# A change to a kernel

A Trainium2 kernel in Tile. Each change is traced through the code before it is run; then its result is given, and at the end why.

## The inputs

The reference program's inputs, by name, type and shape:

~~~text
x: float32 [6250, 256]
src: int32 [100000]
dst: int32 [100000]
L0_gnn_W: float32 [256, 256]
L0_mix_w_qkv: float32 [768, 256, 5]
L0_mix_bn_gamma: float32 [768]
L0_mix_bn_beta: float32 [768]
L0_mix_w_dw: float32 [768, 1, 5]
L0_mix_w_pw: float32 [768, 32, 1]
L0_mix_w_res: float32 [256, 512, 1]
L0_mix_b_res: float32 [256]
L0_ffn_W_gat: float32 [256, 16]
L0_ffn_att_src: float32 [4, 4]
L0_ffn_att_dst: float32 [4, 4]
L0_ffn_b_gat: float32 [16]
L0_ffn_ln_gamma: float32 [16]
L0_ffn_ln_beta: float32 [16]
L0_ffn_W1: float32 [4, 256, 512]
L0_ffn_b1: float32 [4, 512]
L0_ffn_W2: float32 [4, 512, 256]
L0_ffn_b2: float32 [4, 256]
L0_ffn_edge_index: int32 [2, 131072]
L1_gnn_W: float32 [2, 256, 256]
L1_gnn_b: float32 [2, 256]
L1_gnn_resW: float32 [256, 256]
L1_gnn_resb: float32 [256]
L1_mix_w_qkv: float32 [1536, 256]
L1_mix_w_out: float32 [256, 512]
L1_mix_b_out: float32 [256]
L1_ffn_gamma: float32 [256]
L1_ffn_beta: float32 [256]
L1_ffn_Wr: float32 [256, 8]
L1_ffn_br: float32 [8]
L1_ffn_W1: float32 [8, 256, 512]
L1_ffn_b1: float32 [8, 512]
L1_ffn_W2: float32 [8, 512, 256]
L1_ffn_b2: float32 [8, 256]
~~~

## The kernel

This version passes the check below. Parts that the changes do not touch are left out, as marked.

~~~python
import math
from contextlib import ExitStack, nullcontext
from types import SimpleNamespace
import concourse.bass as bass
import concourse.tile as tile
from concourse import mybir
from concourse._compat import with_exitstack
F32 = mybir.dt.float32
F32R = mybir.dt.float32r
BF16 = mybir.dt.bfloat16
I32 = mybir.dt.int32
U16 = mybir.dt.uint16
AF = mybir.ActivationFunctionType
ALU = mybir.AluOpType
AX = mybir.AxisListType
# ... lines 16 to 18 left out
PSUM = bass.MemoryType.PSUM
DRAM = bass.MemoryType.DRAM
P = 128
N = 6250
D = 256
NG = 49
NPAD = NG * P
LAST = N - (NG - 1) * P
NB = NG + 1
# ... lines 28 to 30 left out
ATANH_MAX = 0.5 * math.log((1.0 + MAXN32) / (1.0 - MAXN32))
# ... lines 32 to 38 stand in the diff
def chunks(total, size):
    return [(i, min(size, total - i)) for i in range(0, total, size)]
class Env:
    def __init__(self, ctx, tc):
        self.ctx, self.tc, self.nc = ctx, tc, tc.nc
        self.cp = ctx.enter_context(tc.tile_pool(name="consts", bufs=1))
        self.big = ctx.enter_context(tc.tile_pool(name="big", bufs=1))
        self.sp = ctx.enter_context(tc.tile_pool(name="small", bufs=2))
        self.dp = ctx.enter_context(tc.tile_pool(name="dram", bufs=1, space=DRAM))
        nc, cp = self.nc, self.cp
        self.iota = cp.tile([P, P], F32, name="iota")
        nc.gpsimd.iota(self.iota, pattern=[[1, P]], base=0, channel_multiplier=0,
                       allow_small_or_imprecise_dtypes=True)
        part = cp.tile([P, 1], F32, name="part")
        nc.gpsimd.iota(part, pattern=[[0, 1]], base=0, channel_multiplier=1,
                       allow_small_or_imprecise_dtypes=True)
        self.part = part
        self.ident = cp.tile([P, P], F32, name="ident")
        nc.vector.tensor_scalar(self.ident, self.iota, part, None, op0=ALU.is_equal)
        self.step = cp.tile([P, P], F32, name="step")
        nc.vector.tensor_scalar(self.step, self.iota, -1.0, part, op0=ALU.add, op1=ALU.is_equal)
        nc.vector.tensor_tensor(self.step, self.ident, self.step, op=ALU.subtract)
        nc.vector.tensor_scalar(self.step[:, :1], part, P - 1.0, None, op0=ALU.is_equal)
        nc.vector.tensor_scalar(self.step[:1, :1], self.step[:1, :1], 1.0, None, op0=ALU.add)
        nc.vector.tensor_scalar(self.step, self.step, 0.5, None, op0=ALU.mult)
# ... lines 64 to 66 left out
        nc.vector.tensor_scalar(self.valid, part, float(LAST), None, op0=ALU.is_lt)
# ... lines 68 to 79 left out
        shape = list(like.shape)
# ... lines 81 to 97 left out
        self.tc.keep_in_program_order(self.nc.scalar.preload_act_table_set("natural_log_exp_and_others"))
    def clip_factor(self, out, ss):
        self.rsqrt(out, ss, floor=1e-18, log=True)
        self.nc.vector.tensor_scalar(out, out, ATANH_MAX, 1.0, op0=ALU.mult, op1=ALU.min)
    def stats(self, mv, x):
        st = self.sp.tile([P, 6], F32, tag="bn6", bufs=4, name="bn6")
        self.nc.vector.bn_stats(st, x)
        self.nc.vector.bn_aggr(mv, st)
    def transpose2(self, out, x, pp, tag="tp", dve=False):
        nc = self.nc
        ps = pp.tile([P, 4, P], F32, tag=tag, bufs=2, name="tp")[:, :2]
# ... lines 109 to 133 left out
class Bitonic:
    def __init__(self, e, X, pp, F, streams):
        self.e, self.nc, self.X, self.pp, self.F, self.streams = e, e.nc, X, pp, F, streams
        self.cur = {s: 0 for s in streams}
        self.levels = (F * P - 1).bit_length()
        self.hold = {}
# ... lines 140 to 145 left out
        self.cur[s] = 1 - c
# ... lines 147 to 160 left out
        c, F = k - 7, self.F
# ... lines 162 to 170 left out
        for b0, n in chunks(s[1] - s[0], 4):
            ps = self.pp.tile([P, 512], F32, tag="srt", bufs=2, name="srt_ps")
# ... lines 173 to 180 left out
        self.hold[s] = r
# ... lines 182 to 185 left out
        for ps, b0, n in self.hold[s]:
# ... lines 187 to 193 left out
        D, nb = d // P, self.F // P
        at = {b0 + i: ps[:, i * P : (i + 1) * P] for s in self.streams for ps, b0, n in self.hold[s] for i in range(n)}
# ... lines 196 to 203 left out
    def wide(self, d):
        for s in self.streams:
            a, o = self.swap(s)
        F = self.F
        at = F // (2 * d) * 2 * d
# ... lines 209 to 212 left out
        if at < F:
            m = max(0, F - at - d)
            if m:
# ... lines 216 to 222 stand in the diff
            w += [lambda k=k, c=c, s=s: self.stage(s, 1 << c, k) for k in range(1, 7) for c in range(k - 1, -1, -1)]
            w += stages(s, 6) + [lambda s=s: self.turn(s, 8)]
        for k in range(8, self.levels + 1):
            top = k - 8
# ... lines 227 to 244 stand in the diff
        self.T = self.C + NG * run
        assert self.C % max(run, 1) == 0
        self.F = -(-self.T // P) * P
        nb = self.F // P
        self.streams = [(0, (nb + 1) // 2), ((nb + 1) // 2, nb)]
    def space(self, wp):
        self.X = [wp.tile([P, self.F], F32, name=f"{self.name}_X{i}") for i in range(2)]
    def load_edges(self, t, ap, fill, most):
        nc, C = self.e.nc, self.C
# ... lines 254 to 261 left out
    def prepare(self, wp, key_ap, other_ap, n_act=0):
        e, C, nc = self.e, self.C, self.e.nc
        X = self.X
# ... lines 265 to 280 left out
        nc, C = self.e.nc, self.C
        n_act = n_act // 8 * 8 if n_act < C else C
# ... lines 283 to 286 left out
    def count(self, wp, pp, deg, n_act=0):
        e, C, nc = self.e, self.C, self.e.nc
        n_act = n_act // 8 * 8 if n_act < C else C
        ps = [pp.tile([P, NG], F32, tag="srt", bufs=2, name=f"deg_ps{i}") if m else None
              for i, m in enumerate((n_act, C - n_act))]
# ... lines 292 to 297 left out
            og = wp.tile([P, NG, 8], BF16, tag="og", bufs=2, name="og")
# ... lines 299 to 304 left out
                        ol = wp.tile([P, 4, P], BF16, tag="ola", bufs=2, name="ol")
# ... lines 306 to 308 left out
                ol = wp.tile([P, P, 8], BF16, tag="s_t", bufs=2, name="ol")
# ... lines 310 to 320 left out
                d = pp.tile([P, NG], F32, tag="srt", bufs=2, name="runs_ps")
# ... lines 322 to 329 left out
        at = len(more) / (len(w) + 1)
        mixed, j = [], 0
# ... lines 332 to 343 left out
    def pads(self, wp, pp, deg):
        e, C, T, F, nc = self.e, self.C, self.T, self.F, self.e.nc
        X = self.X[0].bitcast(I32)
        ps = pp.tile([P, NG], F32, tag="srt", bufs=2, name="cnt_ps")
        nc.tensor.matmul(ps, e.ones, deg, start=True, stop=True)
        need_i = wp.tile([P, NG], I32, tag="need_i", name="need_i")
        nc.vector.tensor_scalar(need_i, ps, -1.0, None, op0=ALU.mult)
        nc.vector.tensor_scalar(need_i, need_i, self.run * P - 1, None, op0=ALU.bitwise_and)
        need = wp.tile([P, 2, NG], F32, tag="need", name="need")
        nc.vector.tensor_copy(need[:, 0], need_i)
        for r in range(self.run):
            nc.vector.tensor_scalar(need[:, 1], need[:, 0], -float(r * P), e.part, op0=ALU.add, op1=ALU.is_gt)
            at = wp.tile([P, NG], F32, tag="pad_at", name="pad_at")
            nc.vector.tensor_scalar(at, e.iota[:, :NG], 256.0, -256.0 * NG, op0=ALU.mult, op1=ALU.add)
            nc.vector.tensor_tensor(at, at, need[:, 1], op=ALU.mult)
# ... lines 359 to 366 left out
        nc, C = self.e.nc, self.C
# ... lines 368 to 372 left out
    def mark(self):
        X = self.X[0].bitcast(I32)
# ... lines 375 to 381 stand in the diff
        w += [(lambda i=i: count[i](), 2.0) for i in range(-(-self.C // 8) + 1)]
        if self.run:
            return w + [lambda: self.pads(wp, pp, deg)] + self.sort(pp) + [lambda: self.finish(wp)]
# ... lines 385 to 398 stand in the diff
        self.gidx, self.dl = K, other[:, :T]
        self.gts = wp.tile([1, T], I32, tag=f"{self.name}_lg", name=f"{self.name}_gts")
        nc.vector.tensor_scalar(self.gts, K[:1], 21, 63, op0=ALU.logical_shift_right, op1=ALU.bitwise_and)
        nc.vector.tensor_scalar(dl, K, 13, 255, op0=ALU.logical_shift_right, op1=ALU.bitwise_and)
        nc.vector.tensor_copy(self.dl, dl)
        nc.vector.tensor_scalar(K, K, 8191, None, op0=ALU.bitwise_and)
    def save_rows(self):
        X = self.X[self.net.cur[self.streams[0]]].bitcast(I32)
        self.rows = self.e.dp.tile([1, 1 + self.F * P + 1024], I32, name=f"{self.name}_rows")
        o = self.rows[0, 1 : 1 + self.F * P]
        self.e.nc.sync.dma_start(o.rearrange("(b q j) -> q b j", q=P, j=P), X.rearrange("q (b j) -> q b j", j=P))
    def groups(self, t, engines=(DVE,)):
        n = min(REGS, self.T - t)
        _, regs = self.e.nc.values_load_multi_w_load_instructions(
            self.gts[0:1, t : t + n], engines=list(engines), min_val=0, max_val=NG,
            skip_runtime_bounds_check_because="groups are below 49, or 49 for tiles that are none")
# ... lines 415 to 421 left out
class Tiles:
    run = 1
    def __init__(self, e, wp, kept, kept_g, name, t0, T):
        self.e, self.T = e, T
        t = wp.tile([P, 2, T], F32, name=f"{name}_kept")
        e.nc.sync.dma_start(t, kept[:, :, t0 : t0 + T])
        self.gidx, self.dl = t[:, 0].bitcast(I32), t[:, 1]
        self.gts = wp.tile([1, T], I32, name=f"{name}_gts")
        e.nc.sync.dma_start(self.gts, kept_g[:, t0 : t0 + T])
# ... lines 431 to 437 stand in the diff
    def __init__(self, e, name, n_edges):
        super().__init__(e, name, n_edges)
        self.bins = NG - self.LOW, NG * self.LOW
        self.T = self.C + self.bins[0]
        self.F = -(-(self.C + sum(self.bins)) // P) * P
        self.low0 = self.F - self.C - self.bins[1]
        self.trash = ((self.bins[0] << 21) | (128 << 13) | N)
        cp, dp = e.cp, e.dp
# ... lines 446 to 449 left out
        self.kept_l = dp.tile([P, 2, self.F - self.low0], BF16, name=f"{name}_kept_l")
        self.kept_s = dp.tile([P, self.F - self.low0], F32, name=f"{name}_kept_s")
    def temp(self, wp, shape, dt=I32):
        return wp.tile(shape, dt, tag="s_t", bufs=2, name="s_t")
    def prepare(self, wp, key_ap, other_ap, n_act=0):
        nc, C = self.e.nc, self.C
        key, code = (self.X[i].bitcast(I32)[:, :C] for i in (1, 0))
        t0, t1 = (self.temp(wp, [P, self.F - self.low0])[:, :C] for _ in range(2))
# ... lines 458 to 463 left out
        nc.vector.scalar_tensor_tensor(code, key, 2.0, t0, op0=ALU.mult, op1=ALU.subtract)
# ... lines 465 to 469 left out
        nc.vector.tensor_scalar(t1, oth, 7, None, op0=ALU.arith_shift_right)
# ... lines 471 to 476 left out
        nc.vector.tensor_tensor(t1, t1, code, op=ALU.bitwise_xor)
        nc.vector.tensor_tensor(t1, t1, t0, op=ALU.bitwise_and)
        nc.vector.tensor_tensor(code, code, t1, op=ALU.bitwise_xor)
    def begin_pairs(self, pp):
        self.pairs_ps = pp.tile([self.LOW, NG], F32, tag="srt", bufs=2, name="pairs_ps")
        self.counted = 0
    def end_pairs(self, wp):
        self.pairs = wp.tile([self.LOW, NG], F32, name="pairs")
        self.e.nc.vector.tensor_copy(self.pairs, self.pairs_ps)
    def count_pairs(self, wp, iota8, og, c0, n):
        nc, C = self.e.nc, self.C
        o = wp.tile([P, NG, 8], BF16, tag="og2", bufs=2, name="og2")
# ... lines 489 to 494 left out
    def pads(self, wp, pp, deg):
        e, C, F, nc, L = self.e, self.C, self.F, self.e.nc, self.LOW
        H, B = self.bins[0], sum(self.bins)
        ps = pp.tile([P, 512], F32, tag="srt", bufs=2, name="cnt_ps")
        nc.tensor.matmul(ps[:, :NG], e.ones, deg, start=True, stop=True)
        ps2 = pp.tile([P, 512], F32, tag="srt", bufs=2, name="cnt2_ps")
        for g in range(L):
            sel = wp.tile([L, P], F32, tag="og2", bufs=2, name="pairs_sel")
# ... lines 503 to 505 left out
        ni = wp.tile([P, B], I32, tag="ola", bufs=2, name="bins_i")
# ... lines 507 to 527 left out
        for b0, w in chunks(self.bins[1], P):
# ... lines 529 to 531 left out
        X = self.X[0].bitcast(I32)
# ... lines 533 to 540 left out
        nc, T, low = self.e.nc, self.T, slice(self.low0, self.F)
        K, o = K.bitcast(I32), other.bitcast(I32)
        t0, t1 = (self.temp(wp, [P, self.F - self.low0]) for _ in range(2))
        nc.vector.tensor_scalar(o[:, low], K[:, low], 15, 4095, op0=ALU.logical_shift_right, op1=ALU.bitwise_and)
        same = t1.bitcast(F32)
# ... lines 546 to 554 left out
        K, o, dl = K[:, :T], o[:, :T], other[:, :T]
        nc.vector.tensor_scalar(o, K, 21, 63, op0=ALU.logical_shift_right, op1=ALU.bitwise_and)
        gts = wp.tile([1, T], I32, tag=f"{self.name}_lg", name=f"{self.name}_gts")
# ... lines 558 to 561 left out
        nc.vector.tensor_scalar(K, K, 8191, None, op0=ALU.bitwise_and)
        nc.vector.tensor_scalar(K, K, float(N), None, op0=ALU.min)
# ... lines 564 to 567 left out
        self.main = Tiles(self.e, wp, self.kept, self.kept_g, f"{self.name}_m", 0, self.HIGH_TILES)
    def rest(self, wp):
        return Tiles(self.e, wp, self.kept, self.kept_g, f"{self.name}_r", self.HIGH_TILES, self.T - self.HIGH_TILES)
    def more(self, i):
        return self.e.nc.values_load(self.n_tiles[:, i : i + 1], min_val=0, max_val=self.F,
                                     skip_runtime_bounds_check_because="the sort has as many tiles")
class Pairs:
    def __init__(self, srt):
        self.e, self.srt = srt.e, srt
        self.blocks = srt.e.dp.tile([(srt.F + 1) * P, P], F32, name="pair_blocks")
    def clear(self, wp):
        z = wp.tile([P, P], F32, name="pair_z")
        self.e.nc.vector.memset(z, 0.0)
# ... lines 581 to 607 stand in the diff
                nc.vector.scalar_tensor_tensor(o[:, i], prev[0], same[:, t + i : t + i + 1], s.ps[:, i],
# ... lines 609 to 616 left out
    def sums(self, wp, pp, tag, table, acc):
# ... lines 618 to 634 left out
        def end():
            for k in range(2):
# ... lines 637 to 639 left out
                for i in range(L):
# ... lines 641 to 647 stand in the diff
        self.work = [w if isinstance(w, tuple) else (w, 1.0) for w in work]
        self.per = sum(w for _, w in self.work) / max(steps, 1)
        self.goal = self.done = 0.0
        self.at = 0
    def step(self):
        self.goal += self.per
        while self.at < len(self.work) and self.done + self.work[self.at][1] / 2 <= self.goal + 1e-6:
            f, w = self.work[self.at]
            with self.tc.high_priority(offset=self.ahead) if self.ahead else nullcontext():
                f()
            self.done += w
            self.at += 1
    def finish(self):
        while self.at < len(self.work):
# ... lines 662 to 670 stand in the diff
    for t in range(srt.T):
        with e.tc.high_priority(offset=ahead):
# ... lines 673 to 700 left out
def layernorm_terms(e, name):
    mv = e.cp.tile([P, NG, 2], F32, tag="ln_mv", name=f"{name}_mv")
    rs = e.cp.tile([P, NG], F32, tag="ln_rs", name=f"{name}_rs")
    nb = e.cp.tile([P, NG], F32, tag="ln_nb", name=f"{name}_nb")
    return mv, rs, nb
def layernorm_finish(e, mv, rs, nb):
    e.rsqrt(rs, mv[:, :, 1], bias=EPS)
    e.nc.vector.scalar_tensor_tensor(nb, mv[:, :, 0], -1.0, rs, op0=ALU.mult, op1=ALU.mult)
# ... lines 709 to 920 left out
    def finish(self, c4):
        e, nc = self.e, self.e.nc
        rn = self.wp.tile([P, NG], F32, name="m_rn")
        e.rsqrt(rn, self.ss, floor=1e-30)
        nc.vector.tensor_tensor(c4, self.ss, rn, op=ALU.mult)
        nc.scalar.activation(c4, c4, AF.Tanh)
        nc.vector.tensor_scalar(c4, c4, MAXN, None, op0=ALU.min)
        nc.vector.tensor_tensor(c4, c4, rn, op=ALU.mult)
def layer0_first(e, a, srts, router, pairs):
# ... lines 930 to 936 left out
    table = e.dp.tile([NPAD, D], F32, name="table0")
    mv, rs, nb = layernorm_terms(e, "ln0")
    with e.tc.tile_pool(name="p0", bufs=1) as wp, e.tc.tile_pool(name="p0_ps", bufs=1, space=PSUM) as pp:
        e.signs = Signs(e, wp)
        f = wp.tile([P, NG], F32, name="log_f")
        tscale = wp.tile([P, NG], F32, name="tscale")
        s_src.space(wp)
        s_gat.space(wp)
        mix = Mix0(e, wp, pp, hT, a)
        with e.tc.tile_pool(name="p0a", bufs=1) as w0:
            s_src.prepare(w0, a["src"], a["dst"], s_src.C * 28 // 100)
            router.clear(w0)
            pairs.clear(w0)
            for g0, n in chunks(NG, 4):
                load_nodes(e, acc[:, g0 : g0 + n], a["x"], g0, n)
            nc.vector.memset(acc[:, NG], 0.0)
            w0T = w0.tile([P, 2, D], F32, name="w0")
            nc.sync.dma_start(w0T, a["g0_WT"].rearrange("(k p) o -> p k o", p=P))
            for g in range(NG):
                e.stats(mv[:, g], acc[:, g])
            layernorm_finish(e, mv, rs, nb)
            ss = w0.tile([P, NG], F32, name="xn_ss")
            nc.vector.tensor_tensor(ss, rs, rs, op=ALU.mult)
            nc.vector.scalar_tensor_tensor(ss, mv[:, :, 1], float(D), ss, op0=ALU.mult, op1=ALU.mult)
            logmap_factor(e, w0, f, ss)
            nc.vector.tensor_tensor(rs, rs, f, op=ALU.mult)
            nc.vector.tensor_tensor(nb, nb, f, op=ALU.mult)
            for w in s_src.count(w0, pp, deg_s, s_src.C * 28 // 100):
                w()
            s_src.pads(w0, pp, deg_s)
            nc.vector.tensor_scalar(deg_s, deg_s, 1.0, None, op0=ALU.add)
            e.rsqrt(deg_s, deg_s)
            nc.vector.tensor_scalar(f, f, 0.25, None, op0=ALU.max)
            nc.vector.reciprocal(f, f)
            nc.vector.tensor_tensor(tscale, deg_s, f, op=ALU.mult)
            e.log_table()
            net = Interleave(s_src.sort(pp), 4 * NG)
            for g in range(NG):
                nc.scalar.activation(acc[:, g], acc[:, g], AF.Identity, bias=nb[:, g : g + 1], scale=rs[:, g : g + 1])
                e.transpose2(hT[:, g], acc[:, g], pp, tag="agg")
                net.step()
# ... lines 978 to 987 stand in the diff
            net.finish()
            s_src.finish(wp)
        with e.tc.tile_pool(name="p1", bufs=1, reuse_waits="tile") as w1:
# ... lines 991 to 997 stand in the diff
                x = w1.tile([P, 4, D], F32, tag="m_vv", bufs=2, name="x_in")
                load_nodes(e, x[:, :n], a["x"], g0, n)
                for j in range(n):
                    nc.vector.scalar_tensor_tensor(ft[:, g0 + j], ft[:, g0 + j], c4[:, g0 + j : g0 + j + 1], x[:, j],
                                                   op0=ALU.mult, op1=ALU.add)
    return ft, acc, deg_s
def normalize(e, out, xs, g, rs, nb):
    e.nc.scalar.activation(out, xs[:, g], AF.Identity, bias=nb[:, g : g + 1], scale=rs[:, g : g + 1])
# ... lines 1006 to 1031 left out
class Router:
    CH = 80
    def __init__(self, e, srt):
        self.e, self.srt = e, srt
        self.slots = srt.F * P
        assert srt.n == self.slots
        dram = lambda shape, name: e.dp.tile(shape, F32, name=name)
        self.table = dram([NPAD, 20], "gat_table")
        self.target = dram([NPAD, 4], "gat_target")
        self.at_first = dram([self.slots + NPAD, 4], "gat_first")
        self.sums = dram([self.slots + 1, 24], "gat_sums")
        self.carried = dram([NPAD + 2 * P, 24], "gat_carried")
        self.writes = []
        self.first_i = e.cp.tile([P, NG], I32, name="gat_first_i")
        self.last_i = e.cp.tile([P, NG], I32, name="gat_last_i")
        self.used = e.cp.tile([1, 1], I32, name="gat_used")
    def clear(self, wp):
        nc = self.e.nc
        z = wp.tile([P, 512], F32, name="gat_z")
        nc.vector.memset(z, 0.0)
# ... lines 1052 to 1059 stand in the diff
        v = self.carried[:].rearrange("(p r) c -> p r c", p=P)
        nc.sync.dma_start(v, none[:, None, :].to_broadcast(list(v.shape)))
# ... lines 1062 to 1314 left out
class Experts:
# ... lines 1316 to 1328 left out
    def run(self, xs, yT, gates, g0, n):
# ... lines 1330 to 1340 left out
        for x in range(E + 1):
# ... lines 1342 to 1351 left out
            if prev is not None:
                for j in range(n):
                    ps = pp.tile([P, 512], F32, tag="o", bufs=3, name="o_ps")
                    for hb in range(4):
                        nc.tensor.matmul(ps[:, :D], prev[:, hb, j * P : (j + 1) * P], self.w2[:, 4 * (x - 1) + hb],
                                         start=(hb == 0), stop=(hb == 3))
                    nc.vector.scalar_tensor_tensor(xs[:, g0 + j], ps[:, :D], gates[:, j, x - 1 : x], xs[:, g0 + j],
                                                   op0=ALU.mult, op1=ALU.add)
            prev = hid
def layer_stats(e, xs, name):
    mv, rs, nb = layernorm_terms(e, name)
    for g in range(NG):
        e.stats(mv[:, g], xs[:, g])
    layernorm_finish(e, mv, rs, nb)
    return rs, nb
class Experts0:
    def __init__(self, e, wp, pp, yT, a):
        self.e, self.wp, self.pp, self.yT, self.a = e, wp, pp, yT, a
        nc = e.nc
        self.out = e.dp.tile([NPAD, 4 * D], F32, name="f0_out")
        self.b1 = wp.tile([P, 16], F32, name="f0_b1")
        nc.sync.dma_start(self.b1, a["f0_b1"])
        self.b2 = wp.tile([P, 4, D], F32, name="f0_b2")
        nc.sync.dma_start(self.b2, row_bc(a["f0_b2"].rearrange("x d -> (x d)"), 4 * D))
    def work(self):
        w, old = [], None
        for x in range(4):
            w.append((lambda x=x: self.weights(x), 0.0))
            for g0, n in chunks(NG, 2):
                s = SimpleNamespace(x=x, g0=g0, n=n)
                for hb in range(4):
                    w.append((lambda s=s, hb=hb: self.hidden(s, hb), n))
                    if old is not None and hb % 2 and hb // 2 < old.n:
                        w.append((lambda s=old, j=hb // 2: self.result(s, j), 2.0))
                old = s
        return w + [(lambda s=old, j=j: self.result(s, j), 2.0) for j in range(old.n)]
# ... lines 1388 to 1404 left out
    def result(self, s, j):
        nc = self.e.nc
        ps = self.pp.tile([P, D], F32, tag="o", bufs=2, name="f0_o")
        for hb in range(4):
            nc.tensor.matmul(ps, s.hid[:, hb, j * P : (j + 1) * P], s.w2[:, hb], start=(hb == 0), stop=(hb == 3))
        nc.vector.tensor_tensor(s.y[:, j], ps, self.b2[:, s.x], op=ALU.add)
        if j == s.n - 1:
            nc.sync.dma_start(by_group(self.out, s.g0, s.n)[:, :, s.x * D : (s.x + 1) * D], s.y[:, : s.n])
def layer_stats(e, xs, name):
    mv, rs, nb = layernorm_terms(e, name)
    for g in range(NG):
        e.stats(mv[:, g], xs[:, g])
    layernorm_finish(e, mv, rs, nb)
    return rs, nb
def layer0_second(ctx, e, a, xs, acc, deg_s, router, s_dst, pairs):
    nc = e.nc
    deg_d = e.cp.tile([P, NG], F32, name="deg_d")
    inv_d = e.cp.tile([P, NG], F32, name="inv_d")
    gates = e.cp.tile([P, NG, 4], F32, name="gates0")
    mv, rs, nb = layernorm_terms(e, "ln1")
    yT = acc[:, :NG].rearrange("p g (k n) -> p g k n", k=2)
    wp = ctx.enter_context(e.tc.tile_pool(name="p2", bufs=1))
    with e.tc.tile_pool(name="p2a", bufs=1) as w0, e.tc.tile_pool(name="p2_ps", bufs=1, space=PSUM) as pp:
        router.weights(wp, a)
        ex = Experts0(e, w0, pp, yT, a)
        before = e.tc.tile_pool(name="p2p", bufs=1)
        w1 = before.__enter__()
# ... lines 1432 to 1434 left out
        for g0, n in chunks(NG, 7):
            gs = slice(g0, g0 + n)
            for g in range(g0, g0 + n):
                nc.vector.scalar_tensor_tensor(xs[:, g], acc[:, g], deg_s[:, g : g + 1], xs[:, g],
                                               op0=ALU.mult, op1=ALU.add)
                e.stats(mv[:, g], xs[:, g])
            e.rsqrt(rs[:, gs], mv[:, gs, 1], bias=EPS, log=True)
            nc.vector.scalar_tensor_tensor(nb[:, gs], mv[:, gs, 0], -1.0, rs[:, gs], op0=ALU.mult, op1=ALU.mult)
            for g in range(g0, g0 + n):
                y = w1.tile([P, D], F32, tag="y", bufs=2, name="y")
                normalize(e, y, xs, g, rs, nb)
# ... lines 1446 to 1467 left out
    wp1 = ctx.enter_context(e.tc.tile_pool(name="l1", bufs=1, reuse_waits="tile"))
    pp1 = ctx.enter_context(e.tc.tile_pool(name="l1_ps", bufs=1, space=PSUM))
# ... lines 1470 to 1473 left out
    with e.tc.tile_pool(name="p2t", bufs=1) as w0:
# ... lines 1475 to 1480 left out
        with e.tc.tile_pool(name="p2d", bufs=1, reuse_waits="tile") as w1, e.tc.tile_pool(name="p2d_ps", bufs=1, space=PSUM) as pp:
# ... lines 1482 to 1527 left out
class Conv1:
    def __init__(self, e, wp, pp, a, acc, xs, deg, inv):
        self.e, self.wp, self.pp, self.acc, self.xs, self.deg, self.inv = e, wp, pp, acc, xs, deg, inv
        self.tables = [e.dp.tile([NPAD, D], F32, name=f"table1_{l}") for l in range(2)]
        self.kept = e.dp.tile([NPAD, D], F32, name="kept")
        self.xT = xs.rearrange("p g (k n) -> p g k n", k=2)
        self.kept_xT = e.dp.tile([P, NG * D], F32, name="kept_xT")
        self.w = wp.tile([P, 3, 2, D], F32, name="g1_w")
        e.nc.sync.dma_start(self.w, a["g1_W"].rearrange("(t k p) o -> p t k o", p=P, k=2))
# ... lines 1537 to 1540 left out
    def first(self, g, x):
# ... lines 1542 to 1546 left out
        nc.scalar.activation(self.acc[:, g], ps, AF.Copy, scale=self.deg[:, g : g + 1])
        self.write(0, g)
# ... lines 1549 to 1558 stand in the diff
        self.deg2 = wp.tile([P, NG], F32, name="g1_deg2")
        nc.vector.tensor_tensor(self.deg2, self.deg, self.deg, op=ALU.mult)
# ... lines 1561 to 1569 left out
    def product(self, xT, w, bias):
        nc = self.e.nc
        ps = self.pp.tile([P, D], F32, tag="mm", bufs=2, name="g1_ps")
        for k in range(2):
            nc.tensor.matmul(ps, xT[:, k], w[:, k], start=(k == 0), stop=False)
        r = slice(32 * bias, 32 * bias + 1)
        nc.tensor.matmul(ps, self.e.ones[r], self.bias[r], start=False, stop=True)
        return ps
    def residual(self, l, g):
        nc = self.e.nc
        if l == 0:
            ps = self.product(self.xT[:, g], self.w[:, 2], 0)
            nc.vector.scalar_tensor_tensor(self.acc[:, g], ps, self.inv[:, g : g + 1], self.acc[:, g],
                                           op0=ALU.mult, op1=ALU.add)
        else:
            xT = self.wp.tile([P, 2, P], F32, tag="g1_xT", bufs=2, name="g1_xT")
            self.e.transpose2(xT, self.xs[:, g], self.pp)
            nc.scalar.activation(self.xs[:, g], self.product(xT, self.w[:, 2], 1), AF.Copy)
    def result(self, g):
        e, nc = self.e, self.e.nc
        x = self.wp.tile([P, D], F32, tag="rows", bufs=12, name="g1_x")
        nc.sync.dma_start(x, by_group(self.kept, g, 1)[:, 0])
        xT = self.wp.tile([P, 2, P], F32, tag="g1_xT", bufs=2, name="g1_xT")
        e.transpose2(xT, self.acc[:, g], self.pp)
        ps = self.pp.tile([P, D], F32, tag="mm", bufs=2, name="g1_ps")
        for k in range(2):
            nc.tensor.matmul(ps, xT[:, k], self.w[:, 1, k], start=(k == 0), stop=(k == 1))
# ... lines 1597 to 1605 stand in the diff
        m = wp.tile([P, 2, 16], F32, name="a_wm")
        nc.vector.tensor_reduce(m, self.wkv, axis=AX.X, op=ALU.add)
        nc.vector.tensor_scalar(m, m, 1.0 / 64, None, op0=ALU.mult)
# ... lines 1609 to 1617 stand in the diff
        wp, nc = self.wp, self.e.nc
# ... lines 1619 to 1627 stand in the diff
        for h in range(8):
# ... lines 1629 to 1631 left out
    def normalize(self, s):
        e, nc, st = self.e, self.e.nc, s.st
# ... lines 1634 to 1645 left out
    def matrix(self):
# ... lines 1647 to 1661 left out
        for k in range(2):
            ps = pp.tile([P, 512], F32, tag="kv", bufs=2, name="a_G_ps")
# ... lines 1664 to 1676 stand in the diff
    E = 8
    T = -(-2 * N // P) + 8
    TRASH = NPAD
    def __init__(self, e, wp, a):
        self.e, self.wp, self.a = e, wp, a
        nc, E = e.nc, self.E
        self.w1 = e.dp.tile([E * P, 1028], F32, name="f1_w1")
# ... lines 1684 to 1870 left out
def layer1_first(ctx, e, a, s_dst, conv):
    nc, acc = e.nc, conv.acc
    accf = acc.rearrange("p g d -> p (g d)")
    with ExitStack() as inner:
        wp = inner.enter_context(e.tc.tile_pool(name="l1a", bufs=1, reuse_waits="tile"))
        conv.biases(wp, a)
        conv.wp = wp
        pairs = conv.pairs
        many = s_dst.more(0)
        with e.tc.tile_pool(name="l1r", bufs=1) as w2:
            with e.tc.If(many > s_dst.HIGH_TILES):
                aggregate(e, s_dst.rest(w2), w2, conv.pp, conv.tables[0], accf, bufs=6)
            low = slice(s_dst.low0, s_dst.F - s_dst.LOW_TILES)
# ... lines 1884 to 1910 stand in the diff
            mv, rs, nb = layernorm_terms(e, "ln3")
            e.log_table()
            y = acc[:, :NG]
            def sums(gs):
                for g in range(gs.start, gs.stop):
                    conv.result(g)
                    e.stats(mv[:, g], conv.xs[:, g])
                for g0 in range(gs.start, gs.stop, 4):
                    n = min(4, gs.stop - g0)
                    nc.sync.dma_start(by_group(ex.out, g0, n), conv.xs[:, g0 : g0 + n])
# ... lines 1921 to 1945 left out
def layer1_second(e, ex, out):
    with e.tc.tile_pool(name="l2_ps", bufs=1, space=PSUM) as pp:
        with e.tc.tile_pool(name="l2a", bufs=1, reuse_waits="tile") as wp:
            ex.places(wp, pp)
        with e.tc.tile_pool(name="l2b", bufs=1, reuse_waits="tile") as wp:
# ... lines 1951 to 2009 left out
~~~

## The check

Each version is built for the chip and then run in the instruction-level simulator with its race detector on. The run must end, and the outputs must be finite and agree with the reference within bounds. A version can fail by a data race, a semaphore race, a deadlock, NaN or inf, wrong values, a read of memory that it has not written, or a refusal by the build. The simulator fills memory that was never written with NaN and refuses most reads of bytes that still belong to an earlier tile. Tile gives a tile its slot at its first write; tiles of one tag take their slots in the order in which the code first writes them, while other ready work may be reordered; a deadlock over slots is found when the kernel is built.

## Change 1, to the kernel above

~~~diff
--- before.py
+++ after.py
@@ -32,7 +32,7 @@
 FAR = -1e30
 REGS = 16
 SIGN = -0x80000000
-MAIN = 800
+MAIN = 788
 MARK = 0x20000000
 def row_bc(ap, n):
     return bass.AP(tensor=ap.tensor, offset=ap.offset, ap=[[0, P], [1, n]])
@@ -216,7 +216,7 @@
                 self.minmax(a[:, at : at + m], a[:, at + d : at + d + m], o[:, at : at + m], o[:, at + d : at + d + m])
             end = min(F, at + d)
             self.nc.scalar.activation(o[:, at + m : end], a[:, at + m : end], AF.Copy)
-    def work(self):
+    def work(self, run=0):
         w, S = [], self.streams
         stages = lambda s, top: [lambda c=c: self.stage(s, 1 << c) for c in range(top, -1, -1)]
         for s in S:
@@ -227,18 +227,25 @@
             if top > 6:
                 w.append(lambda top=top: self.first_wide(1 << top))
                 w += [lambda c=c: self.wide(1 << c) for c in range(top - 1, 6, -1)]
+            end = run.bit_length() - 1 if run and k == self.levels else 0
             for s in S:
                 if top > 6:
-                    w += stages(s, 6)
+                    w += stages(s, 6)[: 7 - end]
                 else:
                     w += [lambda s=s, top=top: self.first(s, 1 << top)] + stages(s, top - 1)
+                if run and k == self.levels:
+                    continue
                 w.append(lambda s=s: self.turn(s))
+            if run and k == self.levels:
+                break
             for s in S:
                 w += [lambda s=s: self.first(s, 64)] + stages(s, 5)
                 w.append(lambda s=s, k=k: self.turn(s, k + 1 if k < self.levels else None))
         return w
+ACTN = 60
+EARLY1 = 80
+EARLY4 = 30
 class Sorted:
-    PARTS = 2
     def __init__(self, e, name, n_edges, run=1):
         self.e, self.name, self.n, self.run = e, name, n_edges, run
         self.C = (n_edges + P - 1) // P
@@ -375,7 +382,7 @@
         self.e.nc.vector.tensor_tensor(X, X, self.e.signs.mark.to_broadcast([P, self.F]), op=ALU.bitwise_or)
     def all_work(self, wp, pp, key_ap, other_ap, deg):
         self.streams = [(0, self.F // P)]
-        n_act = self.C // self.PARTS
+        n_act = self.C * ACTN // 100
         w = [(lambda: None, 30.0), lambda: self.prepare(wp, key_ap, other_ap, n_act)]
         count = []
         w.append(lambda: count.extend(self.count(wp, pp, deg, n_act)))
@@ -385,14 +392,10 @@
         return w + [self.mark] + self.sort(pp) + [self.save_rows]
     def sort(self, pp):
         self.net = Bitonic(self.e, self.X, pp, self.F, self.streams)
-        return self.net.work()
+        return self.net.work(self.run)
     def finish(self, wp):
-        nc, T = self.e.nc, self.T
-        K = self.X[self.net.cur[self.streams[0]] ^ 1]
-        for s in self.streams:
-            for ps, b0, n in self.net.hold[s]:
-                nc.scalar.activation(K[:, b0 * P : (b0 + n) * P], ps[:, : n * P], AF.Copy)
-        self.decode(wp, K, self.X[self.net.cur[self.streams[0]]])
+        c = self.net.cur[self.streams[0]]
+        self.decode(wp, self.X[c], self.X[1 - c])
     def decode(self, wp, K, other):
         nc, T = self.e.nc, self.T
         K, dl = K.bitcast(I32)[:, :T], other.bitcast(I32)[:, :T]
@@ -431,7 +434,6 @@
     groups = Sorted.groups
 class Halves(Sorted):
     LOW = 4
-    PARTS = 1
     HIGH_TILES = 592
     LOW_TILES = 320
     FIRST = 48
@@ -581,27 +583,29 @@
         self.e.nc.sync.dma_start(self.blocks[self.srt.F * P :], z)
     def begin(self, wp):
         nc, e = self.e.nc, self.e
-        self.iota = wp.tile([P, P], BF16, name="pair_iota")
-        nc.vector.tensor_copy(self.iota, e.iota)
+        self.iota = wp.tile([P, P, 8], BF16, name="pair_iota")
+        nc.vector.tensor_copy(self.iota, e.iota[:, :, None].to_broadcast([P, P, 8]))
         self.so_far = wp.tile([P, P], F32, name="pair_so_far")
         nc.vector.memset(self.so_far, 0.0)
     def build(self, wp, pp, tag, t0, T, keep):
         nc, srt = self.e.nc, self.srt
-        lanes = wp.tile([P, 2, T], F32, name=f"pair_l{t0}")
+        lanes = wp.tile([P, 2, T], BF16, name=f"pair_l{t0}")
         same = wp.tile([P, T], F32, name=f"pair_s{t0}")
         c = slice(t0 - srt.low0, t0 - srt.low0 + T)
-        nc.gpsimd.dma_start(lanes, srt.kept_l[:, :, c])
+        nc.sync.dma_start(lanes, srt.kept_l[:, :, c])
         nc.sync.dma_start(same, srt.kept_s[:, c])
-        prev = [self.so_far]
+        prev, one = [self.so_far], [None]
         def first(s, t, n):
-            one = wp.tile([P, 2, 4, P], BF16, tag="pair_one", bufs=2, name="pair_one")
-            for i in range(2):
-                for j in range(n):
-                    nc.vector.tensor_scalar(one[:, i, j], self.iota, lanes[:, i, t + j : t + j + 1], None,
-                                            op0=ALU.is_equal)
+            if t % 8 == 0:
+                one[0] = wp.tile([P, 2, P, 8], BF16, tag="pair_one", bufs=2, name="pair_one")
+                m = min(8, T - t)
+                for i in range(2):
+                    nc.vector.tensor_tensor(one[0][:, i, :, :m], self.iota[:, :, :m],
+                                            lanes[:, i, None, t : t + m].to_broadcast([P, P, m]), op=ALU.is_equal)
             s.ps = pp.tile([P, 4, P], F32, tag=tag, bufs=2, name="pair_ps")
             for i in range(n):
-                nc.tensor.matmul(s.ps[:, i], one[:, 0, i], one[:, 1, i], start=True, stop=True)
+                nc.tensor.matmul(s.ps[:, i], one[0][:, 0, :, t % 8 + i], one[0][:, 1, :, t % 8 + i],
+                                 start=True, stop=True)
         def second(s, t, n):
             o = wp.tile([P, 4, P], F32, tag="pair_o", bufs=3, name="pair_o")
             for i in range(n):
@@ -641,7 +645,7 @@
                     nc.tensor.transpose(ps[:, i], o[:, i], self.e.ident)
                 v = acc[:, :L, k * P : (k + 1) * P]
                 nc.vector.tensor_tensor(v, v, ps, op=ALU.add)
-        return [(lambda g=g: step(g), 1.7) for g in range(NG)] + [(end, 1.0)]
+        return [(lambda g=g: step(g), 2.6) for g in range(NG)] + [(end, 2.0)]
 class Interleave:
     def __init__(self, work, steps, tc=None, ahead=0):
         self.tc, self.ahead = tc, ahead
@@ -662,9 +666,9 @@
             with self.tc.high_priority(offset=self.ahead) if self.ahead else nullcontext():
                 self.work[self.at][0]()
             self.at += 1
-def aggregate(e, srt, wp, pp, table, acc, works=(), bufs=8, ahead=1500, lag=0):
+def aggregate(e, srt, wp, pp, table, acc, works=(), bufs=8, ahead=1500, lag=0, early=0):
     nc = e.nc
-    il = [Interleave(list(w), srt.T, e.tc, first) for w, first in works]
+    il = [Interleave(list(w), srt.T - early, e.tc, first) for w, first in works]
     split = table.shape[1] == 2 * D
     dt = F32R if split else F32
     regs, done = None, []
@@ -978,10 +982,10 @@
             mix.batchnorm(acc, w0, net.step)
             for g in range(NG):
                 net.step()
-                ps = pp.tile([P, 512], F32, tag="mm", bufs=1, name="t0_ps")
+                ps = pp.tile([P, D], F32, tag="x", bufs=2, name="t0_ps")
                 for k in range(2):
-                    nc.tensor.matmul(ps[:, :D], hT[:, g, k], w0T[:, k], start=(k == 0), stop=(k == 1))
-                nc.scalar.activation(acc[:, g], ps[:, :D], AF.Copy, scale=tscale[:, g : g + 1])
+                    nc.tensor.matmul(ps, hT[:, g, k], w0T[:, k], start=(k == 0), stop=(k == 1))
+                nc.scalar.activation(acc[:, g], ps, AF.Copy, scale=tscale[:, g : g + 1])
                 if g % 4 == 3 or g == NG - 1:
                     g0, n = g // 4 * 4, g % 4 + 1
                     nc.sync.dma_start(by_group(table, g0, n), acc[:, g0 : g0 + n])
@@ -991,7 +995,7 @@
             mix.wp = w1
             gat = s_gat.all_work(w1, pp, a["edges"][1], a["edges"][0], deg_g) + [lambda: router.places(w1, pp, deg_g)]
             aggregate(e, s_src, w1, pp, table, acc.rearrange("p g d -> p (g d)"),
-                      ((gat, 400), (mix.work(), 0)), bufs=6)
+                      ((gat, 400), (mix.work(), 0)), bufs=6, early=EARLY1)
             mix.finish(c4)
             ft = hT.rearrange("p g k n -> p g (k n)")
             for g0, n in chunks(NG, 4):
@@ -1052,8 +1056,8 @@
         v = self.at_first[: self.slots].rearrange("(p a r) c -> p a (r c)", p=P, r=P)
         for i in range(v.shape[1]):
             nc.sync.dma_start(v[:, i], z)
-        v = self.sums[P * MAIN : self.slots].rearrange("(p a r) c -> p a (r c)", p=P, r=16)
-        nc.sync.dma_start(v, z[:, None, : 16 * 24].to_broadcast(list(v.shape)))
+        v = self.sums[P * MAIN : self.slots].rearrange("(p a r) c -> p a (r c)", p=P, r=4)
+        nc.sync.dma_start(v, z[:, None, : 4 * 24].to_broadcast(list(v.shape)))
         none = wp.tile([P, 24], F32, name="gat_none")
         nc.vector.memset(none, 0.0)
         nc.vector.memset(none[:, :4], FAR)
@@ -1549,10 +1553,16 @@
     def keep(self, g0, n):
         self.e.nc.sync.dma_start(self.kept_xT[:, g0 * D : (g0 + n) * D].rearrange("p (g d) -> p g d", d=D),
                                  self.xs[:, g0 : g0 + n])
+    def again(self, wp, g):
+        xT = wp.tile([P, 2, P], F32, tag="a_xT", bufs=3, name="a_xT")
+        self.e.nc.sync.dma_start(xT.rearrange("p k n -> p (k n)"), self.kept_xT[:, g * D : (g + 1) * D])
+        return xT
     def second(self, g):
         nc, acc = self.e.nc, self.acc
-        nc.vector.tensor_scalar(self.xs[:, g], acc[:, g], self.deg[:, g : g + 1], 0.0, op0=ALU.mult, op1=ALU.max)
-        nc.scalar.activation(acc[:, g], acc[:, g], AF.Relu, scale=self.deg2[:, g : g + 1])
+        if g % 5 < 2:
+            nc.scalar.activation(acc[:, g], acc[:, g], AF.Relu, scale=self.deg2[:, g : g + 1])
+        else:
+            nc.vector.tensor_scalar(acc[:, g], acc[:, g], self.deg2[:, g : g + 1], 0.0, op0=ALU.mult, op1=ALU.max)
         self.write(1, g)
     def biases(self, wp, a):
         nc = self.e.nc
@@ -1597,9 +1607,10 @@
         nc.vector.scalar_tensor_tensor(self.xs[:, g], ps, self.deg[:, g : g + 1], self.xs[:, g],
                                        op0=ALU.mult, op1=ALU.add)
         nc.vector.scalar_tensor_tensor(self.xs[:, g], self.xs[:, g], 0.0, x, op0=ALU.max, op1=ALU.add)
+ATT = 36
 class Attend1:
-    def __init__(self, e, wp, keep, pp, conv, a):
-        self.e, self.wp, self.pp, self.conv, self.a = e, wp, pp, conv, a
+    def __init__(self, e, wp, conv, a):
+        self.e, self.wp, self.conv, self.a = e, wp, conv, a
         nc = e.nc
         self.wkv = wp.tile([P, 2, 16, 64], F32, tag="a_wkv", name="a_wkv")
         nc.sync.dma_start(self.wkv.rearrange("p k h d -> p k (h d)"), a["a_wkvT"].rearrange("(k p) o -> p k o", p=P))
@@ -1609,9 +1620,10 @@
         nc.vector.tensor_tensor(self.wkv, self.wkv, m[:, :, :, None].to_broadcast([P, 2, 16, 64]), op=ALU.subtract)
         self.dots = wp.tile([P, 4, P], F32, name="a_dots")
         nc.vector.memset(self.dots, 0.0)
-        self.G = keep.tile([P, 2, D], F32, name="a_G")
-    def work(self):
-        s = [SimpleNamespace(g=g) for g in range(NG)]
+        self.G = wp.tile([P, 2, D], F32, name="a_G")
+    def work(self, pp, groups, again=False):
+        self.pp = pp
+        s = [SimpleNamespace(g=g, again=again) for g in groups]
         stages = (lambda s: self.features(s, 0), lambda s: self.features(s, 1), self.normalize, self.products)
         return staged([tuple(lambda s=s, f=f: f(s) for f in stages) for s in s], (2.2, 2.2, 1.0, 1.2))
     def features(self, s, j):
@@ -1619,9 +1631,10 @@
         if j == 0:
             s.kv = wp.tile([P, 2, 512], F32, tag="a_kv", bufs=3, name="a_kv")
             s.st = wp.tile([P, 3, 16], F32, tag="a_st", bufs=3, name="a_st")
+            s.xT = self.conv.again(wp, s.g) if s.again else self.conv.xT[:, s.g]
         ps = self.pp.tile([P, 512], F32, tag="kv", bufs=2, name="a_ps")
         for k in range(2):
-            nc.tensor.matmul(ps, self.conv.xT[:, s.g, k],
+            nc.tensor.matmul(ps, s.xT[:, k],
                              self.wkv[:, k, 8 * j : 8 * j + 8].rearrange("p h d -> p (h d)"),
                              start=(k == 0), stop=(k == 1))
         nc.scalar.activation(s.kv[:, j], ps, AF.Copy)
@@ -1664,13 +1677,11 @@
             for i in range(4):
                 nc.tensor.matmul(ps[:, :D], wq[:, i, k * P : (k + 1) * P], m1[:, i], start=(i == 0), stop=(i == 3))
             nc.vector.tensor_copy(self.G[:, k], ps[:, :D])
-    def result(self, wp, g):
-        conv, nc = self.conv, self.e.nc
+    def result(self, g):
+        conv, nc, wp = self.conv, self.e.nc, self.wp
         x = wp.tile([P, D], F32, tag="a_x", bufs=3, name="a_x")
         nc.sync.dma_start(x, by_group(conv.kept, g, 1)[:, 0])
-        xT = wp.tile([P, 2, P], F32, tag="a_xT", bufs=3, name="a_xT")
-        nc.sync.dma_start(xT.rearrange("p k n -> p (k n)"), conv.kept_xT[:, g * D : (g + 1) * D])
-        ps = conv.product(xT, self.G, 2)
+        ps = conv.product(conv.again(wp, g), self.G, 2)
         nc.vector.tensor_tensor(x, x, ps, op=ALU.add)
         nc.sync.dma_start(by_group(conv.kept, g, 1)[:, 0], x)
 class Experts1:
@@ -1884,27 +1895,32 @@
             with e.tc.If(s_dst.more(1) > s_dst.LOW_TILES):
                 for f, _ in pairs.build(w2, conv.pp, "tp", low.start, low.stop - low.start, True):
                     f()
+        mid = ExitStack()
+        att = Attend1(e, mid.enter_context(e.tc.tile_pool(name="att", bufs=1, reuse_waits="tile")), conv, a)
         with e.tc.tile_pool(name="l1b", bufs=1) as w2, e.tc.tile_pool(name="l1b_ps", bufs=1, space=PSUM) as p2:
-            att = Attend1(e, w2, wp, p2, conv, a)
             e.log_table()
             work = blend(pairs.build(w2, conv.pp, "tp", low.stop, s_dst.LOW_TILES, False),
-                         att.work(),
+                         att.work(p2, range(ATT)),
                          [(lambda g=g: conv.residual(0, g), 1.3) for g in range(NG)],
                          [(lambda c=c: conv.keep(*c), 0.0) for c in chunks(NG, 7)])
-            work += pairs.sums(w2, conv.pp, "tp", conv.tables[0], acc) + [(att.matrix, 6.0)]
+            work += pairs.sums(w2, conv.pp, "tp", conv.tables[0], acc)
             aggregate(e, s_dst.main, wp, conv.pp, conv.tables[0], accf, ((work, 0),), bufs=12, lag=6)
         for g in range(NG):
             conv.second(g)
+        for g in range(NG):
+            nc.vector.tensor_scalar(conv.xs[:, g], acc[:, g], conv.inv[:, g : g + 1], None, op0=ALU.mult)
         ex = Experts1(e, ctx.enter_context(e.tc.tile_pool(name="f1", bufs=1, side="right", reuse_waits="tile")), a)
         with e.tc.tile_pool(name="l1q", bufs=1) as w2:
             with e.tc.If(many > s_dst.HIGH_TILES):
                 aggregate(e, s_dst.rest(w2), w2, conv.pp, conv.tables[1], accf, bufs=6)
         with e.tc.tile_pool(name="l1d", bufs=1) as w2, e.tc.tile_pool(name="l1d_ps", bufs=1, space=PSUM) as p2:
-            work = pairs.sums(w2, p2, "kv", conv.tables[1], acc)
-            work += [(lambda g=g: att.result(w2, g), 1.3) for g in range(NG)]
+            work = att.work(p2, range(ATT, NG), True) + [(att.matrix, 6.0)]
+            work += pairs.sums(w2, p2, "kv", conv.tables[1], acc)
+            work += [(lambda g=g: att.result(g), 1.3) for g in range(NG)]
             work += [(lambda g=g: conv.residual(1, g), 1.7) for g in range(NG)] + [lambda: ex.router(w2, p2)]
             work += [(lambda x=x: ex.weights(w2, p2, x), 1.0) for x in range(ex.E)]
-            aggregate(e, s_dst.main, wp, conv.pp, conv.tables[1], accf, ((work, 0),), bufs=12, lag=6)
+            aggregate(e, s_dst.main, wp, conv.pp, conv.tables[1], accf, ((work, 0),), bufs=12, lag=6, early=EARLY4)
+        mid.close()
         ex.second_weights(ctx.enter_context(e.tc.tile_pool(name="f1w", bufs=1, side="right", reuse_waits="tile")))
         with (e.tc.tile_pool(name="l1e", bufs=1, reuse_waits="tile") as w2,
               e.tc.tile_pool(name="l1e_ps", bufs=1, space=PSUM) as p2):
~~~

### Trace

1. The diff, hunk by hunk.
 - `MAIN` 800 to 788: start row of the zeroing of `self.sums`.
 - `Bitonic.work(run)`: the last level drops some column stages and both turns. Touches `X[0]`, `X[1]`, `hold` and PSUM tag `srt`.
 - `PARTS` goes from `Sorted` and `Halves`; `n_act = self.C * ACTN // 100`.
 - `Sorted.finish` decodes straight from `X[cur]`.
 - `Pairs`: `pair_iota` [P,P,8] BF16, `lanes` BF16 by `nc.sync`, `pair_one` [P,2,P,8].
 - `sums` weights; `aggregate(early=)`.
 - `t0_ps` moves from tag `mm` to tag `x`.
 - `Router.clear` zeroes with r=4.
 - `Conv1.again`, `second`, and a loop that writes `conv.xs`.
 - `Attend1` gets its own pool `att`, and its work is split at group 36.

2. `MAIN`. F is a multiple of 128 and 788 = 4·197, so F − 788 divides by 4. For F = 1024 the view is [128, 59, 96], and `z[:, None, : 4 * 24]` gives 96 values from a 512-wide row. With r=16 the split would fail (236/16), which r=4 resolves. The region grows downward by 12·128 rows. The other uses of `MAIN` are left out.

3. The shortened sort: is the result in the right layout? At `k == self.levels` the wide stages run, then `stages(s, 6)[: 7 - end]`. With run=1, `end` is 0 and all seven stages c=6..0 stay. With run=2, `end` is 1 and c=0 is dropped, so two neighbouring tiles stay unordered between themselves. The old code then turned, sorted the 128 entries of each tile, and turned back. Before that first turn a tile is a column and the position in it a partition, which is what `K[:1]` in `decode` expects. Groups are padded to run·P entries by `self.run * P - 1`, so every run of tiles holds one group. Order inside it does not change a sum. `self.T = self.C + NG * run` and `C % run == 0` keep the boundaries on runs.

4. Does run=0 survive? `end` is 0, neither `continue` nor `break` fires, and `save_rows` sees the old sequence. For run≥1, `finish` takes `X[c]`, which the last stage wrote, and the other buffer as scratch. The old `hold` tiles are no longer read. Both streams get equal numbers of stages, so one `cur` serves both. This closes at `self.decode(wp, self.X[c], self.X[1 - c])`.

5. `Halves` and order inside a tile. `same` is built from the pair number `K >> 15 & 4095` of low tiles. High bins, trash and low bins are each padded to 128, and the low part is aligned to the end by `low0`. Each tile has one pair number in every lane, so comparing columns lane by lane is insensitive to the lost order.

6. `n_act` for `Halves`. Formerly `self.C // self.PARTS` with `PARTS = 1` gave n_act = C. In `count`, `n_act // 8 * 8 if n_act < C else C` then gave C, and
 `ps = [pp.tile([P, NG], F32, tag="srt", bufs=2, ...) if m else None for i, m in enumerate((n_act, C - n_act))]`
 made one tile, the second being None. Now, with C = 782 as an example, 782·60//100 = 469, rounded to 464; the remainder is 318. Both m are nonzero, so `deg_ps0` and `deg_ps1` both exist.

7. What else holds `srt` during the count? `begin_pairs` does `self.pairs_ps = pp.tile([self.LOW, NG], F32, tag="srt", bufs=2, ...)` and sets `counted = 0`. `count_pairs(..., c0, n)` adds to it per chunk of eight columns, and `end_pairs` copies it out. Before the change the live set was `deg_ps0` and `pairs_ps`, two tiles for two slots. Now it is `deg_ps0`, `deg_ps1` and `pairs_ps`: three accumulations for two slots.

8. Can the third slot come free in time? The base count mixes its two lists (`at = len(more) / (len(w) + 1)`, `mixed, j = [], 0`), which points at both parts being in progress together. On the first trips the first part writes `deg_ps0` and pairs write `pairs_ps`. The first chunk of the other part then needs a slot. `pairs_ps` is released only after `end_pairs`, which needs all C columns counted, including the second part's. `deg_ps0` is released only after its copy, which follows its last chunk. If that chunk or copy waits for the third tile's first matmul, the wait closes on itself. The Trainium skill's PSUM page makes no allowance here, since the limit is the tag's two slots. The lines that place the copy and call `count_pairs` are left out, so an early evacuation of `deg_ps0` cannot be excluded.

9. Does `gat` have the same trouble? It has no pairs, and its count was already split in two. 60 percent gives two tiles as before. The item count also fits: 464/8 + ceil(318/8) = 58 + 40 = 98 = ceil(782/8), so `count[i]` stays in range for `Halves` too.

10. `Pairs.build`. At t=0 `one[0]` is written for m=8, and t=4 reads columns 4..7 of the same tile. At the tail m = T − t, and matmuls read only n ≤ m columns, so no unwritten byte is read. Values 0..128 are exact in BF16. `kept_l` is BF16, so the sync queue does no cast, which the Trainium skill's DMA page reserves to GpSimd. The matmul step of 8 elements is a legal free step. `pair_one` has two slots; the chunk order keeps one tile in use at a time on TensorE. Growth: 2·2048 for `pair_one` plus 1792 for `pair_iota`; the pool total cannot be formed.

11. `t0_ps` under tag `x`, bufs=2. Other users of `x` and `mm` in `p0_ps` are left out, so the bank sum cannot be formed. The tile is 1 KiB per partition and fits one bank.

12. `second`. `acc` becomes relu(acc·deg²), then `xs = acc * inv`. `residual(0)` adds `ps * inv` to `acc`, which fits inv = 1/deg, so xs = relu(acc)·deg as before. Both engines write disjoint g, and reading `acc` after its write is ordered by Tile.

13. `Attend1`. Groups 0..35 read `conv.xT` before `second` overwrites `xs`. Groups 36..48 read `kept_xT`, written by `keep` in the earlier blend for all 49 groups. `a_xT` has three slots and a group holds one for two stages. `dots` is cleared once and `matrix` comes after all products, while `result` comes after `matrix`. `self.pp` is set when `work(p2, ...)` is called, so `matrix` takes the second pool. `mid` closes after its last user and after the pools opened above it. The tags of `products` are left out.

14. `early`: 80 or 30 fewer steps only raise `per`; `while self.at < len(self.work)` stops the loop safely once the list is done.

15. Weighing. Layout, values and BF16 lanes close on printed lines. What remains is the `srt` tag in `Halves`' count: the removed `PARTS = 1` was what held it at two live accumulators, and the new n_act makes three. The forecast is a slot cycle found at the build, with the reservation that the copy-out of the first accumulator is not printed. Space in `l1b`/`l1d` is a lesser, unformed risk.

Verdict before the run: it deadlocks (chance of passing: 40 in 100).

### Result

The version deadlocked.

~~~text
DeadlockException: Deadlock detected!
Tile ol_21111 (needed by I-21112, InstTensorTensor from kernel.py::317) is waiting for a slot of tag 's_t' of pool 'p2b' (bufs=2); all of that tag's slots are held by ol_20794, ol_20901.
Tile deg_ps1_20703 (needed by I-20796, InstMatmult from kernel.py::302) is waiting for a slot of tag 'srt' of pool 'p2_ps' (bufs=2); all of that tag's slots are held by deg_ps0_20702, pairs_ps_20706.
Tile og_20984 (needed by I-20985, InstTensorTensor from kernel.py::306) is waiting for a slot of tag 'og' (without tag= or offset=, a tile's tag is its name) of pool 'p2b' (bufs=2); all of that tag's slots are held by og_20782, og_20889.
Tile ol_21052 (needed by I-21053, InstActivation from kernel.py::313) is waiting for a slot of tag 'ola' of pool 'p2b' (bufs=2); all of that tag's slots are held by ol_20996, ol_21005.
Tile og2_21101 (needed by I-21102, InstTensorTensor from kernel.py::491) is waiting for a slot of tag 'og2' (without tag= or offset=, a tile's tag is its name) of pool 'p2b' (bufs=2); all of that tag's slots are held by og2_20986, og2_21042.
If the tiles on a line above must be live at the same time, raise bufs= for their tag or give some of them another tag.
  line 2022, in kernel: with _tile.TileContext(nc, schedule_with_timeline_sim=True) as tc:
~~~

## Trying a fix

Steps 7 and 8 found it: in pool 'p2b''s count, deg_ps1_20703 waits for 'srt' in 'p2_ps', whose two slots deg_ps0_20702 and pairs_ps_20706 hold. The repair needs `n_act` equal to C in `Halves`, leaving other sorts ACTN; a third PSUM slot has no proven room.

~~~diff
--- before.py
+++ after.py
@@ -247,4 +247,5 @@
 EARLY4 = 30
 class Sorted:
+    SHARE = ACTN
     def __init__(self, e, name, n_edges, run=1):
         self.e, self.name, self.n, self.run = e, name, n_edges, run
@@ -383,5 +384,5 @@
     def all_work(self, wp, pp, key_ap, other_ap, deg):
         self.streams = [(0, self.F // P)]
-        n_act = self.C * ACTN // 100
+        n_act = self.C * self.SHARE // 100
         w = [(lambda: None, 30.0), lambda: self.prepare(wp, key_ap, other_ap, n_act)]
         count = []
@@ -434,4 +435,5 @@
     groups = Sorted.groups
 class Halves(Sorted):
+    SHARE = 100
     LOW = 4
     HIGH_TILES = 592
~~~

With `SHARE = 100`, `Halves` passes n_act = C, so `C - n_act` is 0 and `deg_ps1` is None. Only `deg_ps0` and `pairs_ps` then hold `srt`, two tiles for two slots, as in the passing kernel; the other sorts keep 60 percent. The patch adds no memory. Faults that the deadlock hid remain possible. So the forecast leans only moderately to a pass. Chance of passing: 69 in 100.

The patched version passed the check.

The run confirms that one degree accumulator in `Halves`' count ends the deadlock, and that the faults the forecast feared do not appear in this check; the patched version was not run on a chip. The patch cures the fault and gives up the `ACTN` split in `Halves`. "the other sorts keep 60 percent" is false for `s_src`, whose count gets `s_src.C * 28 // 100`. A tag of its own for `pairs_ps` was not tried, so "The repair needs `n_act` equal to C" says more than the run shows.

## Why change 1 failed

The rule comes from the tag: tiles of one tag share its `bufs`, so tiles that must be live together may not outnumber those slots. In the kernel before the change, `PARTS = 1` made `n_act` equal to C in `Halves`. The expression `if m else None` then left out the second degree accumulator, which kept room for the pair count. The other waits in the message likely follow from the stuck matmul.

On a chip. The build stops while the instructions are being ordered, so no program exists and nothing reaches a chip.

The trace in hindsight. Steps 6 to 8 decided it. Step 13 is false in "before `second` overwrites `xs`": the new `second` writes `acc[:, g]` and not `xs`, and `xs` is overwritten by the added loop over `conv.xs[:, g]`. Steps 5, 8, 9 and 12 rested partly on left-out lines: the padding of bins, where the copy-out stands, the item list of `count`, and `inv` being 1/`deg`. Step 15 is therefore false where it says that layout and values "close on printed lines". The first result settles step 8's doubt, since the first accumulator was still held. The space risk of step 15 did not come true: the patched version keeps the change's pools in `l1b` and `l1d` and passed.

To carry over. When a change alters a split that decides how many accumulators a shared method opens, count the live tiles of their tag for each subclass, including those a subclass adds such as `pairs_ps`, against `bufs`. When a class constant is removed, work out the value each subclass now gets.
